# Reordered start-up of the DLRM tower: finer interleaving of table splits, lookups and block turns, with the first lifts spread over idle PSUM banks

A Trainium2 kernel in raw Bass, reviewed for correctness before it was run.

## The reference

~~~python
import numpy as np
import jax
import jax.numpy as jnp
def _softmax(x, axis=-1):
    return jax.nn.softmax(x, axis=axis)
def _gelu(x):
    return jax.nn.gelu(x, approximate=True)
def _silu(x):
    return jax.nn.silu(x)
def _sigmoid(x):
    return jax.nn.sigmoid(x)
def _layernorm(x, axis=-1, eps=1e-05):
    m = jnp.mean(x, axis=axis, keepdims=True)
    v = jnp.var(x, axis=axis, keepdims=True)
    return (x - m) / jnp.sqrt(v + eps)
def _scatter_add(tgt, idx, src, axis=0):
    return tgt.at[idx].add(src)
def _segment_sum(src, seg, n):
    return jax.ops.segment_sum(src, seg, n)
kernel_name = 'mk_dlrm_tower_d1_rec_r8_35020c'
def setup_inputs(seed: int=0):
    np.random.seed(seed)
    _w = jnp.asarray
    def _rec_inputs():
        import jax
        import jax.numpy as jnp
        _tk = jax.random.key(seed)
        dense_ctx = jax.random.normal(jax.random.fold_in(_tk, 190), (512, 16), jnp.float32)
        ids = jnp.stack([jax.random.randint(jax.random.fold_in(_tk, 200 + f), (512,), 0, v, jnp.int32) for f, v in enumerate([12500, 125000, 1000, 12500, 12500, 125000, 1000, 1250, 125000, 1000, 1250, 125000, 12500, 125000, 12500, 1000, 1250, 125000, 1000, 12500, 1250, 12500, 1250, 1000, 1000, 1000, 12500, 1000, 12500, 12500, 1000, 1000, 12500, 1250, 1250, 12500, 12500, 1000, 12500])], axis=1)
        tbl_0 = 0.05 * jax.random.normal(jax.random.fold_in(_tk, 500 + 0), (12500, 32), jnp.float32)
        tbl_1 = 0.05 * jax.random.normal(jax.random.fold_in(_tk, 500 + 1), (125000, 32), jnp.float32)
        tbl_2 = 0.05 * jax.random.normal(jax.random.fold_in(_tk, 500 + 2), (1000, 32), jnp.float32)
        tbl_3 = 0.05 * jax.random.normal(jax.random.fold_in(_tk, 500 + 3), (12500, 32), jnp.float32)
        tbl_4 = 0.05 * jax.random.normal(jax.random.fold_in(_tk, 500 + 4), (12500, 32), jnp.float32)
        tbl_5 = 0.05 * jax.random.normal(jax.random.fold_in(_tk, 500 + 5), (125000, 32), jnp.float32)
        tbl_6 = 0.05 * jax.random.normal(jax.random.fold_in(_tk, 500 + 6), (1000, 32), jnp.float32)
        tbl_7 = 0.05 * jax.random.normal(jax.random.fold_in(_tk, 500 + 7), (1250, 32), jnp.float32)
        tbl_8 = 0.05 * jax.random.normal(jax.random.fold_in(_tk, 500 + 8), (125000, 32), jnp.float32)
        tbl_9 = 0.05 * jax.random.normal(jax.random.fold_in(_tk, 500 + 9), (1000, 32), jnp.float32)
        tbl_10 = 0.05 * jax.random.normal(jax.random.fold_in(_tk, 500 + 10), (1250, 32), jnp.float32)
        tbl_11 = 0.05 * jax.random.normal(jax.random.fold_in(_tk, 500 + 11), (125000, 32), jnp.float32)
        tbl_12 = 0.05 * jax.random.normal(jax.random.fold_in(_tk, 500 + 12), (12500, 32), jnp.float32)
        tbl_13 = 0.05 * jax.random.normal(jax.random.fold_in(_tk, 500 + 13), (125000, 32), jnp.float32)
        tbl_14 = 0.05 * jax.random.normal(jax.random.fold_in(_tk, 500 + 14), (12500, 32), jnp.float32)
        tbl_15 = 0.05 * jax.random.normal(jax.random.fold_in(_tk, 500 + 15), (1000, 32), jnp.float32)
        tbl_16 = 0.05 * jax.random.normal(jax.random.fold_in(_tk, 500 + 16), (1250, 32), jnp.float32)
        tbl_17 = 0.05 * jax.random.normal(jax.random.fold_in(_tk, 500 + 17), (125000, 32), jnp.float32)
        tbl_18 = 0.05 * jax.random.normal(jax.random.fold_in(_tk, 500 + 18), (1000, 32), jnp.float32)
        tbl_19 = 0.05 * jax.random.normal(jax.random.fold_in(_tk, 500 + 19), (12500, 32), jnp.float32)
        tbl_20 = 0.05 * jax.random.normal(jax.random.fold_in(_tk, 500 + 20), (1250, 32), jnp.float32)
        tbl_21 = 0.05 * jax.random.normal(jax.random.fold_in(_tk, 500 + 21), (12500, 32), jnp.float32)
        tbl_22 = 0.05 * jax.random.normal(jax.random.fold_in(_tk, 500 + 22), (1250, 32), jnp.float32)
        tbl_23 = 0.05 * jax.random.normal(jax.random.fold_in(_tk, 500 + 23), (1000, 32), jnp.float32)
        tbl_24 = 0.05 * jax.random.normal(jax.random.fold_in(_tk, 500 + 24), (1000, 32), jnp.float32)
        tbl_25 = 0.05 * jax.random.normal(jax.random.fold_in(_tk, 500 + 25), (1000, 32), jnp.float32)
        tbl_26 = 0.05 * jax.random.normal(jax.random.fold_in(_tk, 500 + 26), (12500, 32), jnp.float32)
        tbl_27 = 0.05 * jax.random.normal(jax.random.fold_in(_tk, 500 + 27), (1000, 32), jnp.float32)
        tbl_28 = 0.05 * jax.random.normal(jax.random.fold_in(_tk, 500 + 28), (12500, 32), jnp.float32)
        tbl_29 = 0.05 * jax.random.normal(jax.random.fold_in(_tk, 500 + 29), (12500, 32), jnp.float32)
        tbl_30 = 0.05 * jax.random.normal(jax.random.fold_in(_tk, 500 + 30), (1000, 32), jnp.float32)
        tbl_31 = 0.05 * jax.random.normal(jax.random.fold_in(_tk, 500 + 31), (1000, 32), jnp.float32)
        tbl_32 = 0.05 * jax.random.normal(jax.random.fold_in(_tk, 500 + 32), (12500, 32), jnp.float32)
        tbl_33 = 0.05 * jax.random.normal(jax.random.fold_in(_tk, 500 + 33), (1250, 32), jnp.float32)
        tbl_34 = 0.05 * jax.random.normal(jax.random.fold_in(_tk, 500 + 34), (1250, 32), jnp.float32)
        tbl_35 = 0.05 * jax.random.normal(jax.random.fold_in(_tk, 500 + 35), (12500, 32), jnp.float32)
        tbl_36 = 0.05 * jax.random.normal(jax.random.fold_in(_tk, 500 + 36), (12500, 32), jnp.float32)
        tbl_37 = 0.05 * jax.random.normal(jax.random.fold_in(_tk, 500 + 37), (1000, 32), jnp.float32)
        tbl_38 = 0.05 * jax.random.normal(jax.random.fold_in(_tk, 500 + 38), (12500, 32), jnp.float32)
        _rk = jax.random.fold_in(_tk, 7)
        W_top1 = 0.0363456 * jax.random.normal(jax.random.fold_in(_tk, 801), (757, 512), jnp.float32)
        W_top2 = 0.0441942 * jax.random.normal(jax.random.fold_in(_tk, 802), (512, 256), jnp.float32)
        W_top3 = 0.0625 * jax.random.normal(jax.random.fold_in(_tk, 803), (256, 1), jnp.float32)
        b_top1 = jnp.zeros((512,), jnp.float32)
        b_top2 = jnp.zeros((256,), jnp.float32)
        return (dense_ctx, ids, tbl_0, tbl_1, tbl_2, tbl_3, tbl_4, tbl_5, tbl_6, tbl_7, tbl_8, tbl_9, tbl_10, tbl_11, tbl_12, tbl_13, tbl_14, tbl_15, tbl_16, tbl_17, tbl_18, tbl_19, tbl_20, tbl_21, tbl_22, tbl_23, tbl_24, tbl_25, tbl_26, tbl_27, tbl_28, tbl_29, tbl_30, tbl_31, tbl_32, tbl_33, tbl_34, tbl_35, tbl_36, tbl_37, tbl_38, W_top1, b_top1, W_top2, b_top2, W_top3)
    dense_ctx, ids, tbl_0, tbl_1, tbl_2, tbl_3, tbl_4, tbl_5, tbl_6, tbl_7, tbl_8, tbl_9, tbl_10, tbl_11, tbl_12, tbl_13, tbl_14, tbl_15, tbl_16, tbl_17, tbl_18, tbl_19, tbl_20, tbl_21, tbl_22, tbl_23, tbl_24, tbl_25, tbl_26, tbl_27, tbl_28, tbl_29, tbl_30, tbl_31, tbl_32, tbl_33, tbl_34, tbl_35, tbl_36, tbl_37, tbl_38, W_top1, b_top1, W_top2, b_top2, W_top3 = _rec_inputs()
    def _L0_rec_setup():
        import jax, jax.numpy as jnp
        import numpy as np
        F = 39
        def _pair_indices(f):
            row, col = ([], [])
            for i in range(f - 1):
                for j in range(i + 1, f):
                    row.append(i)
                    col.append(j)
            return (np.array(row, np.int32), np.array(col, np.int32))
        ROW, COL = _pair_indices(F)
        key = jax.random.key(seed)
        k1, k2 = jax.random.split(key)
        B, k = (1024, 32)
        P = F * (F - 1) // 2
        inputs = jax.random.normal(k1, (B, F, k), dtype=jnp.float32)
        w = jax.random.normal(k2, (k, P, k), dtype=jnp.float32)
        return {'inputs': inputs, 'w': w}
    _L0_rec_all = _L0_rec_setup()
    _L0_rec_in = {k: v for k, v in _L0_rec_all.items() if k in ('w',)}
    del _L0_rec_all
    return {'dense_ctx': dense_ctx, 'ids': ids, 'tbl_0': tbl_0, 'tbl_1': tbl_1, 'tbl_2': tbl_2, 'tbl_3': tbl_3, 'tbl_4': tbl_4, 'tbl_5': tbl_5, 'tbl_6': tbl_6, 'tbl_7': tbl_7, 'tbl_8': tbl_8, 'tbl_9': tbl_9, 'tbl_10': tbl_10, 'tbl_11': tbl_11, 'tbl_12': tbl_12, 'tbl_13': tbl_13, 'tbl_14': tbl_14, 'tbl_15': tbl_15, 'tbl_16': tbl_16, 'tbl_17': tbl_17, 'tbl_18': tbl_18, 'tbl_19': tbl_19, 'tbl_20': tbl_20, 'tbl_21': tbl_21, 'tbl_22': tbl_22, 'tbl_23': tbl_23, 'tbl_24': tbl_24, 'tbl_25': tbl_25, 'tbl_26': tbl_26, 'tbl_27': tbl_27, 'tbl_28': tbl_28, 'tbl_29': tbl_29, 'tbl_30': tbl_30, 'tbl_31': tbl_31, 'tbl_32': tbl_32, 'tbl_33': tbl_33, 'tbl_34': tbl_34, 'tbl_35': tbl_35, 'tbl_36': tbl_36, 'tbl_37': tbl_37, 'tbl_38': tbl_38, 'W_top1': W_top1, 'b_top1': b_top1, 'W_top2': W_top2, 'b_top2': b_top2, 'W_top3': W_top3, 'L0_rec_w': _L0_rec_in['w']}
def reference(dense_ctx, ids, tbl_0, tbl_1, tbl_2, tbl_3, tbl_4, tbl_5, tbl_6, tbl_7, tbl_8, tbl_9, tbl_10, tbl_11, tbl_12, tbl_13, tbl_14, tbl_15, tbl_16, tbl_17, tbl_18, tbl_19, tbl_20, tbl_21, tbl_22, tbl_23, tbl_24, tbl_25, tbl_26, tbl_27, tbl_28, tbl_29, tbl_30, tbl_31, tbl_32, tbl_33, tbl_34, tbl_35, tbl_36, tbl_37, tbl_38, W_top1, b_top1, W_top2, b_top2, W_top3, L0_rec_w):
    import jax
    import jax.numpy as jnp
    def _L0_rec_ref(inputs, w):
        import jax, jax.numpy as jnp
        import numpy as np
        F = 39
        def _pair_indices(f):
            row, col = ([], [])
            for i in range(f - 1):
                for j in range(i + 1, f):
                    row.append(i)
                    col.append(j)
            return (np.array(row, np.int32), np.array(col, np.int32))
        ROW, COL = _pair_indices(F)
        p = inputs[:, ROW, :]
        q = inputs[:, COL, :]
        return jnp.einsum('bpc,apc,bpa->bp', p, w, q)
    e = jnp.stack([tbl_0[ids[:, 0]], tbl_1[ids[:, 1]], tbl_2[ids[:, 2]], tbl_3[ids[:, 3]], tbl_4[ids[:, 4]], tbl_5[ids[:, 5]], tbl_6[ids[:, 6]], tbl_7[ids[:, 7]], tbl_8[ids[:, 8]], tbl_9[ids[:, 9]], tbl_10[ids[:, 10]], tbl_11[ids[:, 11]], tbl_12[ids[:, 12]], tbl_13[ids[:, 13]], tbl_14[ids[:, 14]], tbl_15[ids[:, 15]], tbl_16[ids[:, 16]], tbl_17[ids[:, 17]], tbl_18[ids[:, 18]], tbl_19[ids[:, 19]], tbl_20[ids[:, 20]], tbl_21[ids[:, 21]], tbl_22[ids[:, 22]], tbl_23[ids[:, 23]], tbl_24[ids[:, 24]], tbl_25[ids[:, 25]], tbl_26[ids[:, 26]], tbl_27[ids[:, 27]], tbl_28[ids[:, 28]], tbl_29[ids[:, 29]], tbl_30[ids[:, 30]], tbl_31[ids[:, 31]], tbl_32[ids[:, 32]], tbl_33[ids[:, 33]], tbl_34[ids[:, 34]], tbl_35[ids[:, 35]], tbl_36[ids[:, 36]], tbl_37[ids[:, 37]], tbl_38[ids[:, 38]]], axis=1)
    z = _L0_rec_ref(e, L0_rec_w)
    z = z.reshape(z.shape[0], -1)
    h = jnp.concatenate([z, dense_ctx], axis=1)
    h = jnp.maximum(h @ W_top1 + b_top1, 0.0)
    h = jnp.maximum(h @ W_top2 + b_top2, 0.0)
    y = h @ W_top3
    return y
_drawn_inputs = setup_inputs
def setup_inputs(seed=0):
    import zlib
    import numpy as np
    out = dict(_drawn_inputs(seed))
    spreads = {'b_top1': (0.0, 0.1), 'b_top2': (0.0, 0.1)}
    factors = {}
    for name, (base, spread) in spreads.items():
        noise = np.random.default_rng([zlib.crc32(name.encode()), seed]).standard_normal(out[name].shape)
        drawn = base * np.exp(spread * noise) if base else spread * noise
        out[name] = jnp.asarray(drawn.astype(out[name].dtype))
    for name, factor in factors.items():
        out[name] = (out[name] * factor).astype(out[name].dtype)
    return out
~~~

## The kernel before

This version passed the check below.

~~~python
from contextlib import ExitStack
import numpy as np
import concourse.bass as bass
from concourse import mybir
ALU = mybir.AluOpType
ACT = mybir.ActivationFunctionType
BF16 = mybir.dt.bfloat16
F16 = mybir.dt.float16
F32 = mybir.dt.float32
F32R = mybir.dt.float32r
I32 = mybir.dt.int32
P = 128
F = 39
K = 32
B = 512
NCHUNK = B // P
G = P // K
NBLK = -(-F // G)
NDENSE = 16
H1, H2 = 512, 256
M1, M2 = H1 // P, H2 // P
TABLE_ROWS = [12500, 125000, 1000, 12500, 12500, 125000, 1000, 1250, 125000, 1000, 1250, 125000, 12500,
              125000, 12500, 1000, 1250, 125000, 1000, 12500, 1250, 12500, 1250, 1000, 1000, 1000, 12500,
              1000, 12500, 12500, 1000, 1000, 12500, 1250, 1250, 12500, 12500, 1000, 12500]
NHOT = 3
HOT_ROWS = 1000
NSLICE = 8
HP = HOT_ROWS // NSLICE
HOT_BUFS = 3
HOT_FIELDS = [f for f in range(F) if TABLE_ROWS[f] == HOT_ROWS][:G * NHOT]
ORDER = HOT_FIELDS + [f for f in range(F) if f not in HOT_FIELDS]
GROUP = 3
XSLOTS = 4
WCHUNK = 14
WSLOTS = 2
ZTILES = P // G
ZM = ZTILES // G
def in_block(J):
    return min(G, F - G * J)
def make_schedule():
    groups = []
    for J in range(NBLK):
        n = in_block(J)
        src = [G * J + r for r in range(n)]
        every = list(range(G))
        whole = J - J % GROUP
        for s in src:
            for I0 in range(0, whole, GROUP):
                groups.append((J, I0, GROUP, [[(s, every)]] * GROUP))
        for I in range(whole, J):
            groups.append((J, I, 1, [[(s, every)] for s in src[:GROUP]]))
        if n > GROUP and J > whole:
            groups.append((J, whole, J - whole, [[(src[GROUP], every)]] * (J - whole)))
        s = src
        if n == 4:
            groups.append((J, J, 1, [[(s[2], [0]), (s[0], [1]), (s[1], [2, 3])], [(s[3], [0, 2])]]))
        else:
            groups.append((J, J, 1, [[(s[2], [0]), (s[0], [1]), (s[1], [2])]]))
    return groups
GROUPS = make_schedule()
NGROUP = len(GROUPS)
TILE_BASE = [0]
PASS_BASE = [0]
for _g in GROUPS:
    TILE_BASE.append(TILE_BASE[-1] + len(_g[3]))
    PASS_BASE.append(PASS_BASE[-1] + sum(len(t) for t in _g[3]))
NTILE, NPASS = TILE_BASE[-1], PASS_BASE[-1]
NZ = -(-NTILE // ZTILES)
NWCHUNK = -(-NPASS // WCHUNK)
WCOLS = WCHUNK * P
NWCOL = -(-NWCHUNK // G)
GROUP_OF_TILE = [g for g in range(NGROUP) for _ in GROUPS[g][3]]
LAST_GROUP = [max(g for g in range(NGROUP) if GROUPS[g][0] == J) for J in range(NBLK)]
FIRST_GROUP = [min(g for g in range(NGROUP) if GROUPS[g][0] == J) for J in range(NBLK)]
EARLY_Z = 4
SEL_LAG = 2
def plan():
    steps, done, early = [], 0, None
    def sums(upto, exact):
        nonlocal done, early
        end = TILE_BASE[upto + 1] if upto >= 0 else 0
        while done < end and (exact or end - done >= G - done % G):
            n = min(G - done % G, end - done)
            steps.append(("sums", done, n))
            done += n
            if done % ZTILES == 0 or done == NTILE:
                zb = (done - 1) // ZTILES
                steps.append(("z", zb, sum(s[0] == "sums" for s in steps)))
                if zb == EARLY_Z - 1:
                    early = 0
    def turn(J):
        return [("keep", J), ("halve", J)] + [("lift", J, r) for r in range(in_block(J))]
    steps += [("ids", 0), ("split", 0), ("look", 0), ("ids", 1), ("split", 1), ("w", 0), ("look", 1)]
    steps += turn(0)
    steps += [("ids", 2), ("split", 2), ("w", 1), ("look", 2)]
    steps += turn(1)
    steps += [("w", 2), ("w", 3)]
    for J in range(NBLK):
        coming = turn(J + 1) if 2 <= J < NBLK - 1 else []
        for g in range(FIRST_GROUP[J], LAST_GROUP[J] + 1):
            left = LAST_GROUP[J] - g + 1
            while len(coming) >= left:
                steps.append(coming.pop(0))
            if early is not None and early < M1 and g % 2 == 0:
                steps.append(("early", early))
                early += 1
            steps.append(("tiles", g))
            sums(g - SEL_LAG, False)
            sums(g - XSLOTS + 1, True)
        if J == 0:
            steps += turn(2)
    sums(NGROUP - 1, True)
    while early < M1:
        steps.append(("early", early))
        early += 1
    return steps
PLAN = plan()
def pair_of(a, b):
    i, j = min(a, b), max(a, b)
    return i * (2 * F - i - 1) // 2 + (j - i - 1)
def lay_out_weights(w, W_top1):
    wst = np.zeros((NWCOL, G, K, WCHUNK, G, K), w.dtype)
    w1 = np.zeros((NZ * P, H1), W_top1.dtype)
    n = 0
    for g, (J, I0, nI, tiles) in enumerate(GROUPS):
        for i, tile in enumerate(tiles):
            I = I0 + i if nI > 1 else I0
            t = TILE_BASE[g] + i
            for src, rows in tile:
                c, at = n // WCHUNK, n % WCHUNK
                for r in rows:
                    a, b = ORDER[src], ORDER[G * I + r]
                    block = w[:, pair_of(a, b), :]
                    wst[c // G, c % G, :, at, r, :] = block if a > b else block.T
                    z = (t // ZTILES) * P + (t % G) * K + (t % ZTILES // G) * G + r
                    w1[z] = W_top1[pair_of(a, b)]
                n += 1
    return wst.reshape(NWCOL, P, WCOLS), w1
def dlrm_tower(nc, tables, ids, hot_ids, dense_t, wst, w1, w1d, w2, columns, y):
    with ExitStack() as ctx:
        def sb(name, shape, dt=F32):
            return ctx.enter_context(nc.sbuf_tensor(name, shape, dt))
        def sem(name):
            return ctx.enter_context(nc.semaphore(name))
        ids_sb = sb("ids_sb", [P, NCHUNK * F], I32)
        ident = sb("ident", [P, P])
        sel = sb("sel", [P, ZM, K])
        gathered = sb("gathered", [P, 2, NCHUNK, P])
        eT = sb("eT", [P, NBLK, B])
        halves = sb("halves", [P, NCHUNK * G, 4, K])
        stack = sb("stack", [P, 2, G, B])
        w_lo = sb("w_lo", [P, NWCOL, WCOLS])
        w_hi = sb("w_hi", [P, NWCOL, WCOLS])
        wring = sb("wring", [P, WSLOTS, WCHUNK, P])
        prod = sb("prod", [P, XSLOTS, GROUP, B])
        hot = sb("hot", [P, HOT_BUFS, G, B], BF16)
        slice_rows = sb("slice_rows", [P, NSLICE])
        slice_rows_int = sb("slice_rows_int", [P, NSLICE], I32)
        columns_sb = sb("columns_sb", [P, M1 + 2 * M2])
        b1_sb = columns_sb[:, 0:M1]
        b2_sb = columns_sb[:, M1:M1 + M2]
        w3_sb = columns_sb[:, M1 + M2:]
        y_sb = sb("y_sb", [1, B])
        room = sb("room", [P, (NZ + M1) * B])
        z_sb = room[:, 0:NZ * B].rearrange("p (k b) -> p k b", k=NZ)
        h_early = room[:, NZ * B:].rearrange("p (k b) -> p k b", k=M1)
        ntab = NSLICE * K
        part_cols = G * NHOT * ntab // 2
        parts = [room[:, part_cols * i:part_cols * i + part_cols].bitcast(BF16)
                 .rearrange("p (f c) -> p f c", f=G * NHOT) for i in range(3)]
        mlp = sb("mlp", [P, NZ * H1 + M1 * H2 + H1 + B])
        w1_sb = mlp[:, 0:NZ * H1].rearrange("p (k n) -> p k n", k=NZ)
        at = NZ * H1
        w2_sb = mlp[:, at:at + M1 * H2].rearrange("p (k n) -> p k n", k=M1)
        at += M1 * H2
        w1d_sb = mlp[0:NDENSE, at:at + H1]
        dense_sb = mlp[0:NDENSE, at + H1:at + H1 + B]
        tab = mlp[:, 0:G * NHOT * ntab].rearrange("p (f c) -> p f c", f=G * NHOT)
        ids_half = [mlp[:, NZ * H1 + G * B // 2 * i:NZ * H1 + G * B // 2 * (i + 1)].bitcast(F16)
                    .rearrange("p (f b) -> p f b", f=G) for i in range(2)]
        ids_wide = [eT[:, NBLK - G * (i + 1):NBLK - G * i, :].bitcast(I32) for i in range(2)]
        h1_sum = [prod[:, 0, m, :] if m < GROUP else prod[:, 1, 0, :] for m in range(M1)]
        h1_sb = [prod[:, 2, m, :] if m < GROUP else prod[:, 1, 1, :] for m in range(M1)]
        h2_sb = [prod[:, 3, m, :] for m in range(M2)]
        t_ps = [ctx.enter_context(nc.psum_tensor(f"t_ps{i}", [P, GROUP, B], F32)) for i in range(2)]
        z_ps = ctx.enter_context(nc.psum_tensor("z_ps", [P, B], F32))
        side_ps = ctx.enter_context(nc.psum_tensor("side_ps", [P, B], F32))
        h1_ps = [t_ps[0][:, 0, :], t_ps[0][:, 1, :], t_ps[0][:, 2, :], t_ps[1][:, 0, :]]
        h2_ps = [t_ps[1][:, 1, :], t_ps[1][:, 2, :]]
        y_ps = side_ps[0:1, :]
        look_ps = [t_ps[1][:, J, :] for J in range(NHOT)]
        ids_in = sem("ids_in")
        ids_wide_in = [sem(f"ids_wide_in{J}") for J in range(NHOT)]
        tab_in = [sem(f"tab_in{J}") for J in range(NHOT)]
        w_in = [sem(f"w_in{c}") for c in range(NWCOL)]
        mlp_in = sem("mlp_in")
        consts_zero = sem("consts_zero")
        consts_made = sem("consts_made")
        pad_zeroed = sem("pad_zeroed")
        rows_numbered = sem("rows_numbered")
        rows_made = sem("rows_made")
        ids_half_made = sem("ids_half_made")
        part_made = sem("part_made")
        rest_made = sem("rest_made")
        hot_made = sem("hot_made")
        hot_used = sem("hot_used")
        rows_in = [sem(f"rows_in{J}") for J in range(NBLK)]
        turned = sem("turned")
        turned_back = sem("turned_back")
        eT_made = sem("eT_made")
        hi_made = sem("hi_made")
        lo_made = sem("lo_made")
        lo_copied = sem("lo_copied")
        lifted = sem("lifted")
        stack_made = sem("stack_made")
        w_hi_made = sem("w_hi_made")
        w_lo_made = sem("w_lo_made")
        wring_in = [sem(f"wring_in{i}") for i in range(WSLOTS)]
        tiles_made = sem("tiles_made")
        multiplied = sem("multiplied")
        summed = sem("summed")
        z_kept = sem("z_kept")
        early_made = sem("early_made")
        early_kept = sem("early_kept")
        h1_made = sem("h1_made")
        h1_added = sem("h1_added")
        h1_kept = sem("h1_kept")
        h2_made = sem("h2_made")
        h2_kept = sem("h2_kept")
        y_made = sem("y_made")
        y_kept = sem("y_kept")
        y_out = sem("y_out")
        mlp_loads = [(w1_sb, w1.rearrange("(k p) n -> p k n", p=P)),
                     (w2_sb, w2.rearrange("(k p) n -> p k n", p=P)),
                     (w1d_sb, w1d), (dense_sb, dense_t), (columns_sb[:, :], columns)]
        sums = [s for s in PLAN if s[0] == "sums"]
        sums_through = [next(i + 1 for i, s in enumerate(sums) if s[1] + s[2] >= TILE_BASE[g + 1])
                        for g in range(NGROUP)]
        chunk_last_group = [next(g for g in range(NGROUP)
                                 if PASS_BASE[g + 1] >= min(NPASS, (c + 1) * WCHUNK))
                            for c in range(NWCHUNK)]
        block = ctx.enter_context(nc.Block())
        @block.sync
        def _(sp):
            def load_hot(J):
                sp.dma_start(ids_wide[J % 2], hot_ids[J:J + 1, :, :].broadcast_to([P, G, B]))\
                    .then_inc(ids_wide_in[J], 16)
                for f in range(G * J, G * J + G):
                    sp.dma_start(tab[0:HP, f, :], tables[ORDER[f]].rearrange("(p c) d -> p (c d)", c=NSLICE))\
                        .then_inc(tab_in[J], 16)
            def load_w(c):
                sp.dma_start(w_lo[:, c, :], wst[c, :, :]).then_inc(w_in[c], 16)
            def fill_ring(c):
                sp.wait_ge(w_hi_made, c // G + 1)
                sp.wait_ge(w_lo_made, c // G + 1)
                if c >= WSLOTS:
                    sp.wait_ge(tiles_made, chunk_last_group[c - WSLOTS] + 1)
                q = K * (c % G)
                for i, part in enumerate((w_hi, w_lo, w_hi, w_lo)):
                    sp.dma_start(wring[K * i:K * i + K, c % WSLOTS, :, :].rearrange("p a b -> p (a b)"),
                                 part[q:q + K, c // G, :]).then_inc(wring_in[c % WSLOTS], 16)
            sp.dma_start(ids_sb[:, :], ids).then_inc(ids_in, 16)
            load_hot(0)
            load_w(0)
            load_hot(1)
            sp.wait_ge(ids_half_made, 1)
            load_hot(2)
            load_w(1)
            load_w(2)
            load_w(3)
            fill_ring(0)
            fill_ring(1)
            sp.wait_ge(rest_made, 2 * NHOT)
            sp.wait_ge(part_made, 2 * NHOT)
            sp.wait_ge(hot_made, NHOT * NSLICE)
            for dst, src in mlp_loads:
                sp.dma_start(dst, src).then_inc(mlp_in, 16)
            for c in range(WSLOTS, NWCHUNK):
                fill_ring(c)
            sp.wait_ge(y_kept, 1)
            sp.dma_start(y.rearrange("b o -> o b"), y_sb[:, :]).then_inc(y_out, 16)
            sp.wait_ge(y_out, 16)
        @block.gpsimd
        def _(pool):
            pool.memset(ident[:, :], 0.0).then_inc(consts_zero, 1)
            pool.memset(sel[:, :, :], 1.0).then_inc(consts_zero, 1)
            pool.iota(slice_rows_int[:, :], pattern=[[1, NSLICE]], base=0,
                      channel_multiplier=NSLICE).then_inc(rows_numbered, 1)
            pool.wait_ge(consts_zero, 2)
            pool.affine_select(out=ident[:, :], in_=ident[:, :], compare_op=ALU.not_equal, fill=1.0, base=0,
                               pattern=[[-1, P]], channel_multiplier=1).then_inc(consts_made, 1)
            pool.affine_select(out=sel[:, :, :], in_=sel[:, :, :], compare_op=ALU.is_ge, fill=0.0, base=0,
                               pattern=[[P, ZM], [-K, K]], channel_multiplier=1).then_inc(consts_made, 1)
            pool.wait_ge(consts_made, 2)
            pool.affine_select(out=sel[:, :, :], in_=sel[:, :, :], compare_op=ALU.is_ge, fill=0.0, base=K - 1,
                               pattern=[[-P, ZM], [K, K]], channel_multiplier=-1).then_inc(consts_made, 1)
            pool.wait_ge(ids_in, 16)
            for J in range(NHOT, NBLK):
                if J >= NHOT + 2:
                    pool.wait_ge(turned, J - 2 - NHOT + 1)
                    pool.wait_ge(lo_made, J - 2 + 1)
                for r in range(in_block(J)):
                    f = ORDER[G * J + r]
                    for b in range(NCHUNK):
                        pool.indirect_dma_start(
                            gathered[:, J % 2, b, K * r:K * r + K], None, tables[f],
                            bass.IndirectOffsetOnAxis(ap=ids_sb[:, F * b + f:F * b + f + 1], axis=0),
                        ).then_inc(rows_in[J], 16)
        @block.scalar
        def _(act):
            act.wait_ge(rows_numbered, 1)
            act.activation(slice_rows[:, :], slice_rows_int[:, :], ACT.Copy).then_inc(rows_made, 1)
            looked_up = 0
            for step in PLAN:
                if step[0] == "w":
                    c = step[1]
                    act.wait_ge(w_in[c], 16)
                    act.activation(w_hi[:, c, :].bitcast(F32R), w_lo[:, c, :], ACT.Copy).then_inc(w_hi_made, 1)
                elif step[0] == "ids":
                    J = step[1]
                    act.wait_ge(ids_wide_in[J], 16)
                    if J >= 2:
                        act.wait_ge(hot_made, NSLICE * (J - 1))
                    act.activation(ids_half[J % 2], ids_wide[J % 2], ACT.Copy).then_inc(ids_half_made, 1)
                elif step[0] == "split":
                    J = step[1]
                    of = slice(G * J, G * J + G)
                    act.wait_ge(tab_in[J], 16 * G)
                    act.activation(parts[0][0:HP, of, :], tab[0:HP, of, :], ACT.Copy).then_inc(part_made, 1)
                    act.wait_ge(rest_made, 2 * J + 1)
                    act.activation(parts[1][0:HP, of, :], tab[0:HP, of, :], ACT.Copy).then_inc(part_made, 1)
                elif step[0] == "keep":
                    J = step[1]
                    n = K * in_block(J)
                    if J < NHOT:
                        act.wait_ge(hot_used, NSLICE * (J + 1))
                        if J == 0:
                            act.wait_ge(ids_half_made, 2)
                        act.activation(eT[:, J, :], look_ps[J], ACT.Copy).then_inc(eT_made, 1)
                    else:
                        act.wait_ge(turned, J - NHOT + 1)
                        act.activation(eT[0:n, J, :], side_ps[0:n, :], ACT.Copy).then_inc(eT_made, 1)
                elif step[0] == "halve":
                    J = step[1]
                    n = in_block(J)
                    if J > 0:
                        act.wait_ge(lifted, G * J)
                    if J < NHOT:
                        act.wait_ge(turned_back, J + 1)
                        src = side_ps[:, :].rearrange("p (s o k) -> p s o k", o=1, k=K)
                        act.activation(halves[:, :, 0:2, :].bitcast(F32R),
                                       src.broadcast_to([P, NCHUNK * G, 2, K]), ACT.Copy).then_inc(hi_made, 1)
                    else:
                        act.wait_ge(rows_in[J], 16 * n * NCHUNK)
                        if n < G:
                            for b in range(NCHUNK):
                                src = gathered[:, J % 2, b, 0:K * n].rearrange("p (r o k) -> p r o k", o=1, k=K)
                                mm = act.activation(halves[:, G * b:G * b + n, 0:2, :].bitcast(F32R),
                                                    src.broadcast_to([P, n, 2, K]), ACT.Copy)
                            mm.then_inc(hi_made, 1)
                        else:
                            src = gathered[:, J % 2, :, :].rearrange("p s (r o k) -> p (s r) o k", o=1, k=K)
                            act.activation(halves[:, :, 0:2, :].bitcast(F32R),
                                           src.broadcast_to([P, NCHUNK * G, 2, K]), ACT.Copy).then_inc(hi_made, 1)
                    act.wait_ge(lo_made, J + 1)
                    if n < G:
                        for b in range(NCHUNK):
                            ins = act.activation(halves[:, G * b:G * b + n, 3, :].bitcast(F32R),
                                                 halves[:, G * b:G * b + n, 2, :], ACT.Copy)
                        ins.then_inc(lo_copied, 1)
                    else:
                        act.activation(halves[:, :, 3, :].bitcast(F32R), halves[:, :, 2, :],
                                       ACT.Copy).then_inc(lo_copied, 1)
                elif step[0] == "lift":
                    J, r = step[1:]
                    act.wait_ge(lifted, G * J + r + 1)
                    if J >= 2 and r == 0:
                        act.wait_ge(tiles_made, LAST_GROUP[J - 2] + 1)
                    act.activation(stack[:, J % 2, r, :].bitcast(F32R), side_ps[:, :],
                                   ACT.Copy).then_inc(stack_made, 1)
                elif step[0] == "z":
                    act.wait_ge(summed, step[2])
                    act.activation(z_sb[:, step[1], :], z_ps[:, :], ACT.Copy).then_inc(z_kept, 1)
                elif step[0] == "early":
                    m = step[1]
                    if m == 0:
                        act.wait_ge(mlp_in, 16 * len(mlp_loads))
                    act.wait_ge(early_made, m + 1)
                    act.activation(h_early[:, m, :], side_ps[:, :], ACT.Identity,
                                   bias=b1_sb[:, m:m + 1]).then_inc(early_kept, 1)
            for m in range(M1):
                act.wait_ge(h1_added, m + 1)
                act.activation(h1_sb[m], h1_sum[m], ACT.Relu).then_inc(h1_kept, 1)
            for m in range(M2):
                act.wait_ge(h2_made, m + 1)
                act.activation(h2_sb[m], h2_ps[m], ACT.Relu, bias=b2_sb[:, m:m + 1]).then_inc(h2_kept, 1)
            act.wait_ge(y_made, 1)
            act.activation(y_sb[:, :], y_ps, ACT.Copy).then_inc(y_kept, 1)
        @block.vector
        def _(dve):
            for step in PLAN:
                if step[0] == "w":
                    c = step[1]
                    dve.wait_ge(w_hi_made, c + 1)
                    dve.tensor_tensor(w_lo[:, c, :].bitcast(F32R), w_lo[:, c, :], w_hi[:, c, :],
                                      ALU.subtract).then_inc(w_lo_made, 1)
                elif step[0] == "split":
                    J = step[1]
                    of = slice(G * J, G * J + G)
                    dve.wait_ge(part_made, 2 * J + 1)
                    dve.tensor_tensor(tab[0:HP, of, :], tab[0:HP, of, :], parts[0][0:HP, of, :],
                                      ALU.subtract).then_inc(rest_made, 1)
                    dve.wait_ge(rest_made, 2 * J + 1)
                    dve.wait_ge(part_made, 2 * J + 2)
                    dve.tensor_tensor(parts[2][0:HP, of, :], tab[0:HP, of, :], parts[1][0:HP, of, :],
                                      ALU.subtract).then_inc(rest_made, 1)
                elif step[0] == "look":
                    J = step[1]
                    dve.wait_ge(rows_made, 1)
                    dve.wait_ge(ids_half_made, J + 1)
                    for c in range(NSLICE):
                        n = NSLICE * J + c
                        if n >= HOT_BUFS:
                            dve.wait_ge(hot_used, n - HOT_BUFS + 1)
                        dve.tensor_scalar(hot[0:HP, n % HOT_BUFS, :, :], ids_half[J % 2][0:HP, :, :],
                                          slice_rows[0:HP, c:c + 1], None, ALU.is_equal).then_inc(hot_made, 1)
                elif step[0] == "keep" and step[1] == NBLK - 1:
                    dve.memset(eT[K * in_block(NBLK - 1):P, NBLK - 1, :], 0.0).then_inc(pad_zeroed, 1)
                    dve.wait_ge(pad_zeroed, 1)
                elif step[0] == "halve":
                    J = step[1]
                    n = in_block(J)
                    dve.wait_ge(hi_made, J + 1)
                    if J < NHOT:
                        dve.tensor_tensor(halves[:, :, 2, :].bitcast(F32R),
                                          side_ps[:, :].rearrange("p (s k) -> p s k", k=K),
                                          halves[:, :, 0, :], ALU.subtract).then_inc(lo_made, 1)
                    else:
                        src = gathered[:, J % 2, :, 0:K * n].rearrange("p s (r k) -> p s r k", k=K)
                        by_chunk = halves[:, :, :, :].rearrange("p (s r) i k -> p s r i k", r=G)
                        dve.tensor_tensor(by_chunk[:, :, 0:n, 2, :].bitcast(F32R), src,
                                          by_chunk[:, :, 0:n, 0, :], ALU.subtract).then_inc(lo_made, 1)
                elif step[0] == "tiles":
                    g = step[1]
                    J, I0, nI, tiles = GROUPS[g]
                    n = len(tiles)
                    dve.wait_ge(tiles_made, g + 1)
                    if g == FIRST_GROUP[J]:
                        dve.wait_ge(eT_made, J + 1)
                    if g >= XSLOTS:
                        dve.wait_ge(summed, sums_through[g - XSLOTS])
                    if nI > 1:
                        field = eT[:, I0:I0 + n, :]
                    else:
                        field = eT[:, I0:I0 + 1, :].broadcast_to([P, n, B])
                    dve.tensor_tensor(prod[:, g % XSLOTS, 0:n, :], t_ps[g % 2][:, 0:n, :], field,
                                      ALU.mult).then_inc(multiplied, 1)
            for m in range(M1):
                dve.wait_ge(h1_made, m + 1)
                dve.wait_ge(early_kept, m + 1)
                if m == 0:
                    dve.wait_ge(summed, len(sums))
                dve.tensor_tensor(h1_sum[m], h1_ps[m], h_early[:, m, :], ALU.add).then_inc(h1_added, 1)
        @block.tensor
        def _(pe):
            passes = 0
            side_used = []
            def side_free():
                if side_used:
                    pe.wait_ge(*side_used[-1])
            for step in PLAN:
                if step[0] == "look":
                    J = step[1]
                    pe.wait_ge(rest_made, 2 * J + 2)
                    for c in range(NSLICE):
                        n = NSLICE * J + c
                        pe.wait_ge(hot_made, n + 1)
                        for i in range(3):
                            for r in range(G):
                                mm = pe.matmul(look_ps[J][K * r:K * r + K, :],
                                               parts[i][0:HP, G * J + r, K * c:K * c + K],
                                               hot[0:HP, n % HOT_BUFS, r, :],
                                               start=(c == 0 and i == 0), stop=(c == NSLICE - 1 and i == 2))
                        mm.then_inc(hot_used, 1)
                elif step[0] == "keep" and step[1] >= NHOT:
                    J = step[1]
                    n = K * in_block(J)
                    pe.wait_ge(rows_in[J], 16 * in_block(J) * NCHUNK)
                    side_free()
                    for b in range(NCHUNK):
                        mm = pe.transpose(side_ps[0:n, P * b:P * b + P], gathered[:, J % 2, b, 0:n], ident[:, :])
                    mm.then_inc(turned, 1)
                    side_used.append((eT_made, J + 1))
                elif step[0] == "halve" and step[1] < NHOT:
                    J = step[1]
                    pe.wait_ge(consts_made, 3)
                    pe.wait_ge(eT_made, J + 1)
                    side_free()
                    for b in range(NCHUNK):
                        mm = pe.transpose(side_ps[:, P * b:P * b + P], eT[:, J, P * b:P * b + P], ident[:, :])
                    mm.then_inc(turned_back, 1)
                    side_used.append((lo_made, J + 1))
                elif step[0] == "lift":
                    J, r = step[1:]
                    pe.wait_ge(lo_copied, J + 1)
                    side_free()
                    for b in range(NCHUNK):
                        mm = pe.transpose(side_ps[:, P * b:P * b + P],
                                          halves[:, G * b + r, :, :].rearrange("p i k -> p (i k)"), ident[:, :])
                    mm.then_inc(lifted, 1)
                    side_used.append((stack_made, G * J + r + 1))
                elif step[0] == "tiles":
                    g = step[1]
                    J, I0, nI, tiles = GROUPS[g]
                    if g == FIRST_GROUP[J]:
                        pe.wait_ge(stack_made, G * J + in_block(J))
                    if g == 1:
                        pe.wait_ge(eT_made, NHOT)
                    if g >= 2:
                        pe.wait_ge(multiplied, g - 1)
                    for i, tile in enumerate(tiles):
                        for k, (src, _) in enumerate(tile):
                            c = passes // WCHUNK
                            if passes % WCHUNK == 0:
                                pe.wait_ge(wring_in[c % WSLOTS], 16 * G * (c // WSLOTS + 1))
                            mm = pe.matmul(t_ps[g % 2][:, i, :],
                                           wring[:, c % WSLOTS, passes % WCHUNK, :].bitcast(F32R),
                                           stack[:, J % 2, src - G * J, :].bitcast(F32R),
                                           start=(k == 0), stop=(k == len(tile) - 1))
                            passes += 1
                    mm.then_inc(tiles_made, 1)
                elif step[0] == "sums":
                    for t in range(step[1], step[1] + step[2]):
                        g = GROUP_OF_TILE[t]
                        u = t % ZTILES
                        if t == step[1] or g != GROUP_OF_TILE[t - 1]:
                            pe.wait_ge(multiplied, g + 1)
                        if u == 0 and t > 0:
                            pe.wait_ge(z_kept, t // ZTILES)
                        mm = pe.matmul(z_ps[K * (u % G):K * (u % G) + K, :], sel[:, u // G, :],
                                       prod[:, g % XSLOTS, t - TILE_BASE[g], :],
                                       start=(u < G), stop=(u >= ZTILES - G or t >= NTILE - G))
                    mm.then_inc(summed, 1)
                elif step[0] == "early":
                    m = step[1]
                    if m == 0:
                        pe.wait_ge(mlp_in, 16 * len(mlp_loads))
                        pe.wait_ge(z_kept, EARLY_Z)
                    side_free()
                    cols = slice(P * m, P * m + P)
                    pe.matmul(side_ps[:, :], w1d_sb[:, cols], dense_sb[:, :], start=True, stop=False)
                    for zb in range(EARLY_Z):
                        mm = pe.matmul(side_ps[:, :], w1_sb[:, zb, cols], z_sb[:, zb, :],
                                       start=False, stop=(zb == EARLY_Z - 1))
                    mm.then_inc(early_made, 1)
                    side_used.append((early_kept, m + 1))
            pe.wait_ge(multiplied, NGROUP)
            for m in range(M1):
                for zb in range(EARLY_Z, NZ):
                    pe.wait_ge(z_kept, zb + 1)
                    mm = pe.matmul(h1_ps[m], w1_sb[:, zb, P * m:P * m + P], z_sb[:, zb, :],
                                   start=(zb == EARLY_Z), stop=(zb == NZ - 1))
                mm.then_inc(h1_made, 1)
            for k in range(M1):
                pe.wait_ge(h1_kept, k + 1)
                for m in range(M2):
                    mm = pe.matmul(h2_ps[m], w2_sb[:, k, P * m:P * m + P], h1_sb[k],
                                   start=(k == 0), stop=(k == M1 - 1))
                    if k == M1 - 1:
                        mm.then_inc(h2_made, 1)
            side_free()
            for k in range(M2):
                pe.wait_ge(h2_kept, k + 1)
                mm = pe.matmul(y_ps, w3_sb[:, k:k + 1], h2_sb[k], start=(k == 0), stop=(k == M2 - 1))
            mm.then_inc(y_made, 1)
def kernel(**inputs):
    import concourse.bacc as bacc
    from concourse.bass_utils import run_bass_kernel_spmd
    a = {k: np.asarray(v) for k, v in inputs.items()}
    wst, w1 = lay_out_weights(a["L0_rec_w"], a["W_top1"])
    arrays = {f"tbl_{f}": np.ascontiguousarray(a[f"tbl_{f}"]) for f in range(F)}
    arrays["ids"] = np.ascontiguousarray(a["ids"].reshape(NCHUNK, P, F).transpose(1, 0, 2).reshape(P, -1))
    arrays["hot_ids"] = np.ascontiguousarray(a["ids"].T[HOT_FIELDS].reshape(NHOT, G, B))
    arrays["dense_t"] = np.ascontiguousarray(a["dense_ctx"].T)
    arrays["wst"], arrays["w1"] = wst, w1
    arrays["w1d"] = np.ascontiguousarray(a["W_top1"][F * (F - 1) // 2:])
    arrays["w2"] = np.ascontiguousarray(a["W_top2"])
    arrays["columns"] = np.concatenate(
        [a[n].reshape(-1, P).T for n in ("b_top1", "b_top2", "W_top3")], axis=1)
    nc = bacc.Bacc("TRN2", target_bir_lowering=False, num_devices=1)
    ap = {name: nc.dram_tensor(name, v.shape, mybir.dt.from_np(v.dtype), kind="ExternalInput").ap()
          for name, v in arrays.items()}
    y = nc.dram_tensor("y", (B, 1), F32, kind="ExternalOutput").ap()
    dlrm_tower(nc, [ap[f"tbl_{f}"] for f in range(F)],
               *(ap[n] for n in ("ids", "hot_ids", "dense_t", "wst", "w1", "w1d", "w2", "columns")), y)
    r = run_bass_kernel_spmd(nc, [arrays], core_ids=[0])
    return r.results[0]["y"]
~~~

## The change

The change shortens the phase before the first tile multiplies. Each table split becomes two plan steps and each lookup two half-lookups, so that ScalarE, VectorE and TensorE can interleave the three hot blocks, and the conversion of the second half of the weights moves behind the tiles of block 1. The lifts of the hot blocks no longer share `side_ps`: rows 1 to 3 go to `z_ps` and to banks of `t_ps` that are idle then, so that TensorE can run ahead of ScalarE's copies. Table loads are issued before the wide ids, and both early blocks before the first weights.

~~~diff
--- before.py
+++ after.py
@@ -89,13 +89,15 @@
                 if zb == EARLY_Z - 1:
                     early = 0
     def turn(J):
         return [("keep", J), ("halve", J)] + [("lift", J, r) for r in range(in_block(J))]
-    steps += [("ids", 0), ("split", 0), ("look", 0), ("ids", 1), ("split", 1), ("w", 0), ("look", 1)]
-    steps += turn(0)
-    steps += [("ids", 2), ("split", 2), ("w", 1), ("look", 2)]
-    steps += turn(1)
-    steps += [("w", 2), ("w", 3)]
+    half = NSLICE // 2
+    lifts = [turn(J)[2:] for J in range(NHOT)]
+    steps += [("split", 0, 0), ("ids", 0), ("split", 0, 1), ("split", 1, 0), ("look", 0, 0, half), ("ids", 1),
+              ("split", 1, 1), ("look", 0, half, NSLICE), ("split", 2, 0), ("w", 0), ("look", 1, 0, half),
+              ("keep", 0), ("split", 2, 1), ("ids", 2), ("look", 1, half, NSLICE), ("halve", 0),
+              ("look", 2, 0, half), ("keep", 1), *lifts[0], ("look", 2, half, NSLICE),
+              ("halve", 1), ("w", 1), ("keep", 2), *lifts[1]]
     for J in range(NBLK):
         coming = turn(J + 1) if 2 <= J < NBLK - 1 else []
         for g in range(FIRST_GROUP[J], LAST_GROUP[J] + 1):
             left = LAST_GROUP[J] - g + 1
@@ -107,15 +109,18 @@
             steps.append(("tiles", g))
             sums(g - SEL_LAG, False)
             sums(g - XSLOTS + 1, True)
         if J == 0:
-            steps += turn(2)
+            steps += turn(2)[1:]
+        elif J == 1:
+            steps += [("w", 2), ("w", 3)]
     sums(NGROUP - 1, True)
     while early < M1:
         steps.append(("early", early))
         early += 1
     return steps
 PLAN = plan()
+SPLITS = [s[1:] for s in PLAN if s[0] == "split"]
 def pair_of(a, b):
     i, j = min(a, b), max(a, b)
     return i * (2 * F - i - 1) // 2 + (j - i - 1)
 def lay_out_weights(w, W_top1):
@@ -188,8 +193,14 @@
         h1_ps = [t_ps[0][:, 0, :], t_ps[0][:, 1, :], t_ps[0][:, 2, :], t_ps[1][:, 0, :]]
         h2_ps = [t_ps[1][:, 1, :], t_ps[1][:, 2, :]]
         y_ps = side_ps[0:1, :]
         look_ps = [t_ps[1][:, J, :] for J in range(NHOT)]
+        def lift_ps(J, r):
+            if J >= NHOT or r == 0:
+                return side_ps[:, :]
+            if r == 1:
+                return z_ps[:, :]
+            return t_ps[J // 2][:, r - 2, :]
         ids_in = sem("ids_in")
         ids_wide_in = [sem(f"ids_wide_in{J}") for J in range(NHOT)]
         tab_in = [sem(f"tab_in{J}") for J in range(NHOT)]
         w_in = [sem(f"w_in{c}") for c in range(NWCOL)]
@@ -242,13 +253,13 @@
         block = ctx.enter_context(nc.Block())
         @block.sync
         def _(sp):
             def load_hot(J):
-                sp.dma_start(ids_wide[J % 2], hot_ids[J:J + 1, :, :].broadcast_to([P, G, B]))\
-                    .then_inc(ids_wide_in[J], 16)
                 for f in range(G * J, G * J + G):
                     sp.dma_start(tab[0:HP, f, :], tables[ORDER[f]].rearrange("(p c) d -> p (c d)", c=NSLICE))\
                         .then_inc(tab_in[J], 16)
+                sp.dma_start(ids_wide[J % 2], hot_ids[J:J + 1, :, :].broadcast_to([P, G, B]))\
+                    .then_inc(ids_wide_in[J], 16)
             def load_w(c):
                 sp.dma_start(w_lo[:, c, :], wst[c, :, :]).then_inc(w_in[c], 16)
             def fill_ring(c):
                 sp.wait_ge(w_hi_made, c // G + 1)
@@ -260,15 +271,14 @@
                     sp.dma_start(wring[K * i:K * i + K, c % WSLOTS, :, :].rearrange("p a b -> p (a b)"),
                                  part[q:q + K, c // G, :]).then_inc(wring_in[c % WSLOTS], 16)
             sp.dma_start(ids_sb[:, :], ids).then_inc(ids_in, 16)
             load_hot(0)
+            load_hot(1)
             load_w(0)
-            load_hot(1)
             sp.wait_ge(ids_half_made, 1)
             load_hot(2)
-            load_w(1)
-            load_w(2)
-            load_w(3)
+            for c in range(1, NWCOL):
+                load_w(c)
             fill_ring(0)
             fill_ring(1)
             sp.wait_ge(rest_made, 2 * NHOT)
             sp.wait_ge(part_made, 2 * NHOT)
@@ -322,14 +332,15 @@
                     if J >= 2:
                         act.wait_ge(hot_made, NSLICE * (J - 1))
                     act.activation(ids_half[J % 2], ids_wide[J % 2], ACT.Copy).then_inc(ids_half_made, 1)
                 elif step[0] == "split":
-                    J = step[1]
+                    J, i = step[1:]
                     of = slice(G * J, G * J + G)
-                    act.wait_ge(tab_in[J], 16 * G)
-                    act.activation(parts[0][0:HP, of, :], tab[0:HP, of, :], ACT.Copy).then_inc(part_made, 1)
-                    act.wait_ge(rest_made, 2 * J + 1)
-                    act.activation(parts[1][0:HP, of, :], tab[0:HP, of, :], ACT.Copy).then_inc(part_made, 1)
+                    if i == 0:
+                        act.wait_ge(tab_in[J], 16 * G)
+                    else:
+                        act.wait_ge(rest_made, SPLITS.index((J, 0)) + 1)
+                    act.activation(parts[i][0:HP, of, :], tab[0:HP, of, :], ACT.Copy).then_inc(part_made, 1)
                 elif step[0] == "keep":
                     J = step[1]
                     n = K * in_block(J)
                     if J < NHOT:
@@ -375,9 +386,9 @@
                     J, r = step[1:]
                     act.wait_ge(lifted, G * J + r + 1)
                     if J >= 2 and r == 0:
                         act.wait_ge(tiles_made, LAST_GROUP[J - 2] + 1)
-                    act.activation(stack[:, J % 2, r, :].bitcast(F32R), side_ps[:, :],
+                    act.activation(stack[:, J % 2, r, :].bitcast(F32R), lift_ps(J, r),
                                    ACT.Copy).then_inc(stack_made, 1)
                 elif step[0] == "z":
                     act.wait_ge(summed, step[2])
                     act.activation(z_sb[:, step[1], :], z_ps[:, :], ACT.Copy).then_inc(z_kept, 1)
@@ -404,22 +415,22 @@
                     dve.wait_ge(w_hi_made, c + 1)
                     dve.tensor_tensor(w_lo[:, c, :].bitcast(F32R), w_lo[:, c, :], w_hi[:, c, :],
                                       ALU.subtract).then_inc(w_lo_made, 1)
                 elif step[0] == "split":
-                    J = step[1]
+                    J, i = step[1:]
                     of = slice(G * J, G * J + G)
-                    dve.wait_ge(part_made, 2 * J + 1)
-                    dve.tensor_tensor(tab[0:HP, of, :], tab[0:HP, of, :], parts[0][0:HP, of, :],
-                                      ALU.subtract).then_inc(rest_made, 1)
-                    dve.wait_ge(rest_made, 2 * J + 1)
-                    dve.wait_ge(part_made, 2 * J + 2)
-                    dve.tensor_tensor(parts[2][0:HP, of, :], tab[0:HP, of, :], parts[1][0:HP, of, :],
+                    dve.wait_ge(part_made, SPLITS.index((J, i)) + 1)
+                    if i == 1:
+                        dve.wait_ge(rest_made, SPLITS.index((J, 0)) + 1)
+                    rest = tab[0:HP, of, :]
+                    dve.tensor_tensor(parts[2][0:HP, of, :] if i else rest, rest, parts[i][0:HP, of, :],
                                       ALU.subtract).then_inc(rest_made, 1)
                 elif step[0] == "look":
-                    J = step[1]
-                    dve.wait_ge(rows_made, 1)
-                    dve.wait_ge(ids_half_made, J + 1)
-                    for c in range(NSLICE):
+                    J, c0, c1 = step[1:]
+                    if c0 == 0:
+                        dve.wait_ge(rows_made, 1)
+                        dve.wait_ge(ids_half_made, J + 1)
+                    for c in range(c0, c1):
                         n = NSLICE * J + c
                         if n >= HOT_BUFS:
                             dve.wait_ge(hot_used, n - HOT_BUFS + 1)
                         dve.tensor_scalar(hot[0:HP, n % HOT_BUFS, :, :], ids_half[J % 2][0:HP, :, :],
@@ -467,13 +478,20 @@
             side_used = []
             def side_free():
                 if side_used:
                     pe.wait_ge(*side_used[-1])
+            def lift_bank_free(J, r):
+                if J < NHOT and r > 0:
+                    if J > 0:
+                        pe.wait_ge(stack_made, G * (J - 1) + r + 1)
+                else:
+                    side_free()
             for step in PLAN:
                 if step[0] == "look":
-                    J = step[1]
-                    pe.wait_ge(rest_made, 2 * J + 2)
-                    for c in range(NSLICE):
+                    J, c0, c1 = step[1:]
+                    if c0 == 0:
+                        pe.wait_ge(rest_made, SPLITS.index((J, 1)) + 1)
+                    for c in range(c0, c1):
                         n = NSLICE * J + c
                         pe.wait_ge(hot_made, n + 1)
                         for i in range(3):
                             for r in range(G):
@@ -502,20 +520,24 @@
                     side_used.append((lo_made, J + 1))
                 elif step[0] == "lift":
                     J, r = step[1:]
                     pe.wait_ge(lo_copied, J + 1)
-                    side_free()
+                    lift_bank_free(J, r)
                     for b in range(NCHUNK):
-                        mm = pe.transpose(side_ps[:, P * b:P * b + P],
+                        mm = pe.transpose(lift_ps(J, r)[:, P * b:P * b + P],
                                           halves[:, G * b + r, :, :].rearrange("p i k -> p (i k)"), ident[:, :])
                     mm.then_inc(lifted, 1)
-                    side_used.append((stack_made, G * J + r + 1))
+                    if J >= NHOT or r == 0:
+                        side_used.append((stack_made, G * J + r + 1))
                 elif step[0] == "tiles":
                     g = step[1]
                     J, I0, nI, tiles = GROUPS[g]
                     if g == FIRST_GROUP[J]:
                         pe.wait_ge(stack_made, G * J + in_block(J))
+                    if g == 0:
+                        pe.wait_ge(stack_made, 2 * G)
                     if g == 1:
+                        pe.wait_ge(stack_made, 3 * G)
                         pe.wait_ge(eT_made, NHOT)
                     if g >= 2:
                         pe.wait_ge(multiplied, g - 1)
                     for i, tile in enumerate(tiles):
~~~

## The check

The check is the build for the chip, then a run in the instruction-level simulator with its race detector on. The run must end, and the outputs must be finite and agree with the reference within bounds. The ways it can end:

A. it passes
B. a data race: two accesses to the same memory (SBUF, PSUM or DRAM) that nothing orders, a PSUM bank conflict among them
C. a semaphore race: a wait that different increments can meet, or an increment or clear that is not ordered with a wait and can change what the wait sees
D. deadlock or hang: instructions wait on each other for ever, whether the build finds the cycle, the simulator stops, or the run times out
E. NaN or inf turns up in an output or on the way
F. wrong values: finite, but they differ from the reference by more than the check allows
G. a read of memory that was never written or still holds another tile's data, or an access out of bounds
H. the build refuses the kernel: no space, an operand or instruction that the hardware rules do not allow, or a check of the builder such as low-precision accumulation
I. the chip stops the program with an error

## The review, before the run

The risk lies in the new PSUM sharing, then in semaphore counts that depended on the old step order, then in a cycle between the in-order engines.

**PSUM banks of the lifts.** `lift_ps` gives r=0 `side_ps`, r=1 `z_ps`, and r=2,3 `t_ps[J // 2][:, r - 2, :]`. That is `t_ps[0]` banks 0 and 1 for J=0,1, and `t_ps[1]` banks 0 and 1 for J=2.
- J=0, r>0 waits for nothing, and these are the first uses of those banks.
- J=1 waits for `stack_made >= r+1`, exactly ScalarE's copy of lift (0,r). J=2 waits for `4+r+1`, which frees `z_ps` from lift (1,1).
- Lifts (2,2) and (2,3) overwrite `look_ps[0]` and `look_ps[1]`. TensorE has already waited `eT_made >= 1, 2, 3` at halves 0 to 2, so those keeps are finished.
- Lifts of block 0 fall between the halves of look 2, whose open accumulation is in `t_ps[1][:, 2, :]`. They touch only `side_ps`, `z_ps` and `t_ps[0]`. Per the Trainium skill's PSUM page, a starting write clears bits only in its own bank, so the partial sum survives.
- Tiles 0 write `t_ps[0]` banks 0 and 1: `pe.wait_ge(stack_made, 2 * G)` covers lift (1,3), count 8. Tiles 1 write all of `t_ps[1]`: `stack_made >= 12` and `eT_made >= 3` cover it.
- The first sums into `z_ps` come at g=3, when `TILE_BASE[2]` is 5, after the wait for 12 at g=1.

**`side_ps`.** Only r=0 or J>=3 appends to `side_used`. Halve 1 waits for `stack_made >= 1`, halve 2 for 5, and keep 3 for 9; each is the last read of that bank. Lift (J,0) waits for `lo_made >= J+1`, and VectorE has waited for `hi_made` by then, so both readers are done.

**Split counts.** `SPLITS` is (0,0),(0,1),(1,0),(1,1),(2,0),(2,1). ScalarE raises `part_made` and VectorE `rest_made` once per entry in that order, so `SPLITS.index(...) + 1` is exact. Look J waits for `rest_made` 2, 4, 6. The in-place subtract is followed by VectorE's own wait before `parts[2]`.

**Aliases.**
- `ids_wide[1]` is `eT` blocks 2 to 5. Keep 2 comes after ids 1, and keep 0 still waits for `ids_half_made >= 2`.
- The reload of `ids_wide[0]` waits for ids 0.
- Ids 2 rewrites `ids_half[0]` after `hot_made >= 8`, which is all of look 0 although look is now split.
- The loads into `mlp` wait for `rest_made` 6, `part_made` 6 and `hot_made` 24, the totals.
- `z_sb` and `h_early` over `parts` are written long after `hot_used >= 24`.

**`halves` and `stack`.** Halve J waits for `lifted >= 4J`. Lift 2 reuses stack slot 0 after `tiles_made >= 1`.

**Deadlock.** Walking the four streams:
- ScalarE's keep 0 needs `hot_used` 8. VectorE has issued all of look 0 before it needs split (2,0), and TensorE needs only `rest_made` 2.
- VectorE's split (2,1) needs `part_made` 6, which follows keep 0.
- Halve 0 follows look 1 on both VectorE and TensorE.
- Lifts 0 need `lo_copied` 1, which needs VectorE's halve 0, placed before look 2.
- Halve 1 needs `lifted` 4; TensorE's lifts come before the rest of look 2, and VectorE is free to feed that.
- Halve 2 needs `eT_made` 3, from keep 2 before lifts 1.
- Moving w 2 and w 3 is harmless: chunk 8 starts at pass 112, while blocks 0 and 1 use 12 passes. Chunks 4 to 7 need only w 1.

**Plan coverage.** Every ids, split, look half, keep, halve, lift and w step appears once; keep 2 is dropped from `turn(2)[1:]`.

**Numerics, shapes and space.** Operands, arithmetic and allocations are unchanged; all lift targets are fp32 [128, 512], one bank each.

Least trusted: `lift_bank_free` for J=2, because its wait does not name the lookup readers of `t_ps[1]`. The earlier `eT_made` waits on the same engine close it.

Chances: A 92%, B 3%, C 1%, D 1.5%, E 0.3%, F 1%, G 0.5%, H 0.5%, I 0.2%.

Forecast: A.

## The result

The version passed the check.

## Which parts matter

Each of these was run through the same check:

- the change without its part at lines 264 to 331 (from `load_w(0)`) of the kernel before: read memory that it had not written, or went out of bounds ("RuntimeError: Attempt to read data for sbuf tensor room (id: 22) accessed memory that's uninitialized")
- the change without its part at lines 379 to 421 (from `act.activation(stack[:, J % 2, r, :].bitcast(F32R), side_ps[:, :],`) of the kernel before: failed with a data race ("RaceCondition: Single-core race (core 0) / READ(mlp) without proper synchronization with prior op WRITE(mlp) which is DVE instruction #3, but this READ is only synchronized with DVE instructions through #1. / Prior Instruction I-770 : DVE TensorTensor wait:S[part_made]>=1 out=[dt.float32@mlp_set:[[5120, 125], [1, 1024]]] in=[dt.float32@mlp_set:[[5120, 125], [1, 1024]], dt.bfloat16@room_set:[[10240, 125], [1, 1024]]] op=AluOpType.subtract  update:S[rest_made]++1")

## Why

The change alters the sync engine's load order, the plan, and the three engine bodies that walk the plan and must all read it the same way. The two runs with a part left out test part of that agreement.

**Split counts: tested by runs.** `SPLITS` lists the split steps in plan order: (0,0), (0,1), (1,0), (1,1), (2,0), (2,1). ScalarE raises `part_made` once per entry and VectorE raises `rest_made` once per entry. `dve.wait_ge(part_made, SPLITS.index((J, i)) + 1)` therefore names exactly one copy.

- **First omission.** This left ScalarE's old body, which makes two copies at every split step, so twelve in all. By count, the third increment is then ScalarE's second pass over block 0. VectorE's step (1,0) waits for 3 and reads `parts[0]` of block 1, which no engine has written. `parts` is a view of `room`, the tensor the tool named; the message does not name the reader, so this is inference from the counts. That part also holds the new load order, which writes nothing in `room`.
- **Second omission.** This left VectorE's old body, which issues two subtracts at every split step. Steps (0,0) and (0,1) are its first two, so its third subtract repeats the in-place one on block 0. The tool's prior op fits: it waits for `part_made` 1 and covers 125 partitions by 1024 columns. VectorE's fourth subtract reads the same columns after a wait for `rest_made` 1, which its first subtract has already met; that fits a read ordered only through instruction 1. ScalarE's step (0,1) does not fit, because VectorE's second subtract already waits for its copy (`part_made` 2). The message does not name the reader, so this too is inference.

**Lift banks: by the code; no omission isolates them.** These waits hold the newly shared banks apart.

- Block 0's lifts for r=1 to 3 are the first uses of `z_ps` and of banks 0 and 1 of `t_ps[0]`. They need no wait.
- Block 1 waits for `pe.wait_ge(stack_made, G * (J - 1) + r + 1)`, which is the copy of block 0's lift out of the same bank.
- Group 0 writes banks 0 and 1 of `t_ps[0]`. The copies of lifts (1,2) and (1,3) are increments 7 and 8, and `pe.wait_ge(stack_made, 2 * G)` covers both. The older first-group wait for 4 would have let the matmuls overwrite them.
- Group 1 writes `t_ps[1]`, where lifts (2,2) and (2,3) are increments 11 and 12. Its older wait asks only for 8, so `pe.wait_ge(stack_made, 3 * G)` is needed. It also frees `z_ps` before the first sums, which follow group 3.

Lifts (2,2) and (2,3) land on `look_ps[0]` and `look_ps[1]`. The last readers there are keep 0 and keep 1. `pe.wait_ge(eT_made, J + 1)` in halves 0 and 1 stands earlier on TensorE, so both keeps are done.

**Split lookups.** The slice number `n = NSLICE * J + c` still rises in plan order, so `hot_made` and `hot_used` keep their meaning. Ids 2 rewrites `ids_half[0]` after `hot_made` 8, which is still all of look 0.

**Keep 2.** It moved ahead of lifts 1, and `turn(2)[1:]` drops its old place. Without that slice ScalarE would raise `eT_made` once too often, and later waits on it would pass one keep early (not run).

**What is not settled.** The second omission also returned ScalarE's lift copy to `side_ps` and VectorE's lookup to all eight slices at every look step, but its run stopped on the split race. No run isolates a lift wait, the load order, the halved lookups or the later `("w", 2)` and `("w", 3)`. Any time saved is not shown.

## On a chip

The Trainium skill's PSUM page says that two engines in one bank and quadrant at once raise an error on the chip and can corrupt data; by the code, the `stack_made` and `eT_made` waits keep the newly shared banks apart. Whether the new order is faster on a chip rests on nothing shown.

## The review in hindsight

The forecast was right. Two steps decided it: numbering the `SPLITS` entries against both semaphores, and numbering `stack_made` from 1 to 12 against each bank's next writer. Both omissions broke the first of these, in line with the review's statement that each engine raises its count "once per entry in that order".

The place named least trusted, `lift_bank_free` for block 2, was closed by an argument that holds in the code, but no run with a part left out tested it.

One sentence names a wait that TensorE makes directly only in part of the cases: "Lift (J,0) waits for `lo_made >= J+1`". That is the `side_free` entry only for the hot blocks. From block 3 on, the last entry comes from keep (`eT_made`) or from an early step (`early_kept`). The order still holds there, because the lift waits for `lo_copied`, which ScalarE raises only after its own wait for `lo_made`; and the halve of those blocks reads `gathered` and not `side_ps`.

## What to carry to other kernels

When a plan step that several engines walk is cut into smaller steps, recount every increment and every wait on each engine. One body left at the old grain repeats its work: in these runs that ended in a read of unwritten memory when ScalarE's body was left and in a data race when VectorE's was. When a bank is lent to a new user, number the copies out of it and check that the next writer waits for the last of them.
